# A change to a kernel

A Trainium2 kernel in raw Bass for eight cores. Each change is traced through the code before it is run; then its result is given, and at the end why.

## The inputs

From the reference program:

~~~python
kernel_name = 'mk_macaron_d1_jaxref_1024_02a5f0'
def setup_inputs(seed: int = 0):
    np.random.seed(seed)
    _w = jnp.asarray
    def _L0_attn_setup():
        import jax, jax.numpy as jnp
        import numpy as np
        D_MODEL = 1024
        N_HEADS = 16
        HEAD_DIM = D_MODEL // N_HEADS
        key = jax.random.key(seed)
        ks = jax.random.split(key, 9)
        B, T = (2, 2048)
        s = 1.0 / np.sqrt(D_MODEL)
        x = jax.random.normal(ks[0], (B, T, D_MODEL), dtype=jnp.float32)
        Wq = jax.random.uniform(ks[1], (D_MODEL, D_MODEL), jnp.float32, -s, s)
        bq = jax.random.uniform(ks[2], (D_MODEL,), jnp.float32, -s, s)
        Wk = jax.random.uniform(ks[3], (D_MODEL, D_MODEL), jnp.float32, -s, s)
        bk = jax.random.uniform(ks[4], (D_MODEL,), jnp.float32, -s, s)
        Wv = jax.random.uniform(ks[5], (D_MODEL, D_MODEL), jnp.float32, -s, s)
        bv = jax.random.uniform(ks[6], (D_MODEL,), jnp.float32, -s, s)
        Wp = jax.random.uniform(ks[7], (D_MODEL, D_MODEL), jnp.float32, -s, s)
        bp = jax.random.uniform(ks[8], (D_MODEL,), jnp.float32, -s, s)
        return {'x': x, 'Wq': Wq, 'bq': bq, 'Wk': Wk, 'bk': bk, 'Wv': Wv, 'bv': bv, 'Wp': Wp, 'bp': bp}
    _L0_attn_in = _L0_attn_setup()
    def _L0_ffn_setup():
        import jax, jax.numpy as jnp
        import numpy as np
        E = 8
        K = 2
        D = 1024
        B, N = (4, 4096)
        DC = 512
        key = jax.random.key(seed)
        ks = jax.random.split(key, 6)
        x = jax.random.normal(ks[0], (B, N, D), jnp.float32)
        cond = jax.random.normal(ks[1], (B, N, DC), jnp.float32)
        mask = jnp.ones((B, N), jnp.float32)
        W_shared = jax.random.normal(ks[2], (D, D), jnp.float32) * 0.02
        W_expert = jax.random.normal(ks[3], (D, D), jnp.float32) * 0.02
        W_gate = jax.random.normal(ks[4], (D, E - 1), jnp.float32) * 0.02
        bias = jnp.zeros((D,), jnp.float32)
        return dict(x=x, cond=cond, mask=mask, W_shared=W_shared, W_expert=W_expert, W_gate=W_gate, bias=bias)
    _L0_ffn_in = _L0_ffn_setup()
    _d = {
        "L0_attn_x": _L0_attn_in["x"],
        "L0_attn_Wq": _L0_attn_in["Wq"],
        "L0_attn_bq": _L0_attn_in["bq"],
        "L0_attn_Wk": _L0_attn_in["Wk"],
        "L0_attn_bk": _L0_attn_in["bk"],
        "L0_attn_Wv": _L0_attn_in["Wv"],
        "L0_attn_bv": _L0_attn_in["bv"],
        "L0_attn_Wp": _L0_attn_in["Wp"],
        "L0_attn_bp": _L0_attn_in["bp"],
        "L0_ffn_cond": _L0_ffn_in["cond"],
        "L0_ffn_mask": _L0_ffn_in["mask"],
        "L0_ffn_W_shared": _L0_ffn_in["W_shared"],
        "L0_ffn_W_expert": _L0_ffn_in["W_expert"],
        "L0_ffn_W_gate": _L0_ffn_in["W_gate"],
        "L0_ffn_bias": _L0_ffn_in["bias"],
    }
    _x0 = _d["L0_attn_x"]
    _d["L0_attn_x"] = jax.random.normal(jax.random.fold_in(jax.random.key(seed), 1), (16, 2048, 1024), dtype=_x0.dtype)
    del _x0
    return _d
~~~

## The kernel

This version passes the check below. Parts that the changes do not touch are left out, as marked.

~~~python
import contextlib
import numpy as np
import concourse.bass as bass
import concourse.mybir as mybir
from concourse.bass_utils import run_bass_kernel_spmd
F32 = mybir.dt.float32
BF16 = mybir.dt.bfloat16
AF = mybir.ActivationFunctionType
ALU = mybir.AluOpType
AX = mybir.AxisListType
D = 1024
SEQ = 2048
NSEQ = 2
NCHUNK = 8
NTILE = 32
DCN = 8
HPN = 8
EPS = 1e-5
SCALE = 0.125
BOUND = -0.55 * SCALE
NXA = 6
NXC = 12
NXN = 4
NQK = 4
NVT = 3
NST = 6
QUADS = [(i // 4, i % 4, hp, j, i * HPN + hp) for i in range(NCHUNK) for hp in range(HPN)
         for j in range(0, 4 * (i % 4) + 4, 2)]
NQUAD = len(QUADS)
NUNIT = NCHUNK * HPN
START = [0] * (NUNIT + 1)
DIAG = [0] * (NQUAD + 1)
for _k, _q in enumerate(QUADS):
    START[_q[4] + 1] = _k + 1
    DIAG[_k + 1] = DIAG[_k] + (_q[3] >= 4 * _q[1])
LAG = 2
RING = 10240
LOC, PRED = [], []
for _u in range(NUNIT):
# ... lines 40 to 47 left out
    PRED.append(_best[0])
def is_end(k):
    return 0 <= k < NQUAD and k + 1 == START[QUADS[k][4] + 1]
def is_diag(k):
    return 0 <= k < NQUAD and DIAG[k + 1] > DIAG[k]
def is_full(k):
    return 0 <= k < NQUAD and QUADS[k][3] < 4 * QUADS[k][1]
FULL = [0] * (NQUAD + 1)
for _k in range(NQUAD):
    FULL[_k + 1] = FULL[_k] + is_full(_k)
def k_off(c, j):
    return max(0, j - 4 * c) * 128
WSLOT = [j % 14 for j in range(32)] + [4, 5, 6, 7, 8, 9, 0, 1] + [7, 8, 9, 8, 9, 9, 14, 15]
WUSE = [sum(WSLOT[i] == WSLOT[j] for i in range(j)) for j in range(48)]
WPREV = [max([-1] + [i for i in range(j) if WSLOT[i] == WSLOT[j]]) for j in range(48)]
ON_POOL = (17, 19, 21, 23)
def ffn_order(l, i):
    out = []
    for t in range(4):
        for h in range(2):
            out.append(("f", l, 4 * i + t, h))
        if t:
            out.append(("sx", l, 4 * i + t - 1))
    out.append(("sx", l, 4 * i + 3))
    return out
def qkv_order(i):
    return ([("q", i, hp) for hp in range(HPN)] + [("k", i, hp) for hp in range(HPN)]
            + [("v", 4 * i + t, h) for t in range(4) for h in range(2)])
# ... lines 76 to 79 left out
    def one_cast():
        if cast:
            j = cast.pop(0)
            o.extend([("wc", j)] + [("wl", k) for k in range(40) if WPREV[k] == j])
    def ws(j):
        o.extend([("ws", j)] + [("wl", k) for k in range(40) if WPREV[k] == 2 * j or WPREV[k] == 2 * j + 1])
# ... lines 86 to 253 left out
HEAVY = ("q", "k", "v", "f", "p")
DIRECT = NUNIT - 2
def loaded_by(i):
    return min(HPN * i + HPN, DIRECT) - 1
def step_cols(k):
    c, j = QUADS[k][1], QUADS[k][3]
    return [512 - k_off(c, j + m) for m in range(2)]
def valued(k):
    if k >= NQUAD:
        return [k - LAG]
    m = k - START[QUADS[k][4]]
    if m < 2:
        return [k - LAG] if k >= LAG else []
    return [] if m % 2 else [k - LAG, k - LAG + 1]
def scalar_work(k):
    w = sum(250 + 1.68 * n for n in step_cols(k)) if k < NQUAD else 0
    return w + 1230 * is_end(k - LAG - 1)
def tensor_work(k):
    n = 0.42 * sum(step_cols(k)) if k < NQUAD else 0
    v = valued(k)
    return 240 + n + 120 * bool(v) + 0.62 * sum(sum(step_cols(q)) for q in v)
MATMUL = 213
NDC = 8
def make_order():
# ... lines 278 to 281 left out
    def loads():
        nonlocal loaded
        while loaded < NUNIT and START[loaded + 1] <= avail and START[PRED[loaded] + 1] <= max(0, k - LAG):
            out.append(("al", loaded))
            loaded += 1
    heavy = [e[0] in HEAVY for e in other]
    first = other.index(("v", 3, 1))
    end = len(other) - 1
# ... lines 290 to 293 left out
    total = sum(heavy[first + 1:end + 1])
    ready = [sum(heavy[first + 1:other.index(("v", 4 * i + 3, 1)) + 1]) + 6 for i in range(NCHUNK)]
    elapsed = need = 0
    ends, stores = [], []
    p = hold = wait = pend = 0
    def step():
        nonlocal k, elapsed, need
        out.append(("qd", k))
        v = k - LAG
        if is_end(v):
            out.append(("oe", QUADS[v][4]))
            ends.append(QUADS[v][4])
        if is_diag(k - 1):
            out.append(("mk", k - 1))
        if is_full(k - 1):
            out.append(("ps", k - 1))
        elapsed = tensor_work(k) + min(max(0, elapsed - need), 500)
        need = 2500
        if k < NQUAD:
            slow = 0
            for i in range(QUADS[k][4] // HPN, NCHUNK):
                until = ready[i + 1] if i + 1 < NCHUNK else total
                todo = range(k, START[HPN * (i + 1)])
                ahead = max(1, until - p) * NDC * MATMUL + sum(tensor_work(q) for q in todo)
                slow = max(slow, ahead / sum(scalar_work(q) for q in todo))
            need = scalar_work(k) * slow
        k += 1
        loads()
    def spread():
        u = ends.pop(0)
        out.append(("bc", u))
        stores.append([u, 2])
    for n, e in enumerate(other):
        if e[0] == "ol":
            while loaded_by(e[1]) not in stored:
                if ends:
                    spread()
                elif stores:
                    u = stores.pop(0)[0]
                    out.append(("os", u))
                    stored.add(u)
# ... lines 335 to 339 left out
        if n > first:
# ... lines 341 to 346 left out
            for m in range(NDC):
                free = NQUAD <= k < NQUAD + LAG or k < avail and (hold < 0 or k < before)
                if ends:
                    if not m and elapsed >= 2400 and (not free or elapsed + 4 * MATMUL >= need):
                        spread()
                        if free:
                            step()
                elif free and elapsed >= need and m not in (1, NDC - 1):
# ... lines 355 to 365 left out
        if e[0] == "v" and e[1] % 4 == 3 and e[2] == 1:
            pend, wait = START[HPN * (e[1] // 4) + HPN], 2 if e[1] > 3 else 5
            hold, before = wait + 4, START[HPN * (e[1] // 4)]
    while ends or stores:
        if ends:
            spread()
        out.append(("os", stores.pop(0)[0]))
    return out
ORDER = make_order()
def by_dma(e):
    return e[0] == "t" and (e[1], e[2] // 4) not in ((0, 0), (0, 1), (1, 0), (2, NCHUNK - 1))
SHARED = {}
EARLY = [0] * 8
_uses = [0] * 8
_banks = (6, 7, 0, 1, 2, 3, 4)
_turn = 0
for _e in ORDER:
    if _e[0] == "pt":
        _e = _e[1]
    if _e == ("qd", 0):
        EARLY = list(_uses)
        _banks = (6, 7)
    elif _e == ("oe", NUNIT - 1):
        _banks = (6, 7, 0, 1, 2, 3, 4, 5)
    if _e[0] in ("bb", "t", "ga", "f", "q", "k", "v", "n", "b2", "bc", "p") and not by_dma(_e) and _e not in SHARED:
        _b = _banks[_turn % len(_banks)]
        _turn += 1
        SHARED[_e] = (_b, _uses[_b])
        _uses[_b] += 1
ATTENDED = {_e for _e in ORDER[ORDER.index(("oe", NUNIT - 1)):] if _e in SHARED}
ON_DVE = {("t", 0, 4), ("t", 0, 5)} | {("t", 1, _n) for _n in range(4)}
ON_ACT = {("a", 0, _n) for _n in range(4, 8)} | {("a", 1, _n) for _n in range(3)}
XNUSE = {}
for _e in ORDER:
    if _e[0] == "a":
        XNUSE[_e] = len(XNUSE)
XNENTRY = {v: k for k, v in XNUSE.items()}
TDMA = {}
for _e in ORDER:
# ... lines 405 to 407 left out
RCOUNT = {}
_n = [0, 0, 0]
for _e in ORDER:
    if _e[0] in ("r", "rt"):
# ... lines 412 to 414 left out
def x_home(n):
    return (n, 0) if n < 8 else ((n - 8) % NXA, (n - 8) // NXA + 1)
def qk_n(i, hp, is_k):
    return 16 * i + 8 * is_k + hp
def build_program():
    nc = bass.Bass("TRN2", target_bir_lowering=False, dynamic_dma_scratch_size=4096)
    x_in = nc.dram_tensor("x", [NSEQ * SEQ, D], F32, kind="ExternalInput").ap()
    out = nc.dram_tensor("out", [NSEQ * SEQ, D], F32, kind="ExternalOutput").ap()
    wts = nc.dram_tensor("wts", [2, 4, 128, D], F32, kind="ExternalInput").ap()
    wte = nc.dram_tensor("wte", [2, 4, 128, D], F32, kind="ExternalInput").ap()
    wtq = nc.dram_tensor("wtq", [D, D], F32, kind="ExternalInput").ap()
    wtk = nc.dram_tensor("wtk", [D, D], F32, kind="ExternalInput").ap()
    wtv = nc.dram_tensor("wtv", [D, D], F32, kind="ExternalInput").ap()
    wtp = nc.dram_tensor("wtp", [D, D], F32, kind="ExternalInput").ap()
    wg = nc.dram_tensor("wg", [128, DCN, 7], F32, kind="ExternalInput").ap()
    b_q = nc.dram_tensor("b_q", [128, DCN], F32, kind="ExternalInput").ap()
    b_k = nc.dram_tensor("b_k", [128, DCN], F32, kind="ExternalInput").ap()
    b_v = nc.dram_tensor("b_v", [1, D], F32, kind="ExternalInput").ap()
    b_p = nc.dram_tensor("b_p", [1, D], F32, kind="ExternalInput").ap()
    b_f = nc.dram_tensor("b_f", [1, D], F32, kind="ExternalInput").ap()
    x1d = nc.dram_tensor("x1d", [NTILE, 128, D], F32, kind="Internal").ap()
    qd = nc.dram_tensor("qd", [NSEQ, HPN, 128, SEQ], BF16, kind="Internal").ap()
    kd = nc.dram_tensor("kd", [NSEQ, HPN, 128, SEQ], BF16, kind="Internal").ap()
    vd = nc.dram_tensor("vd", [NSEQ, HPN, 128, 16, 128], BF16, kind="Internal").ap()
    od = nc.dram_tensor("od", [NCHUNK, HPN, 128, 512], BF16, kind="Internal").ap()
    with contextlib.ExitStack() as st:
        def sb(name, shape, dt):
            return st.enter_context(nc.sbuf_tensor(name, shape, dt))
        def sem(name):
            return st.enter_context(nc.semaphore(name))
        WF = sb("WF", [128, DCN, D], BF16)
        WP = sb("WP", [128, DCN, D], BF16)
        WQKV = sb("WQKV", [128, 3, DCN, D], BF16)
        WGT = sb("WGT", [128, DCN, 7], BF16)
        WGS = sb("WGS", [128, DCN, 7], F32)
        BQ = sb("BQ", [128, DCN], F32)
        BK = sb("BK", [128, DCN], F32)
        BV = sb("BV", [128, D], BF16)
        BP = sb("BP", [128, D], BF16)
        BF = sb("BF", [128, D], BF16)
        TRI = sb("TRI", [128, 128], BF16)
        IDE = sb("IDE", [128, 128], BF16)
        ONES = sb("ONES", [128, 128], BF16)
        SEL = sb("SEL", [128, 2, 128], BF16)
        BD = sb("BD", [128, 2, 32], BF16)
        ATT = sb("ATT", [128, NST * 2 * D], BF16)
        PT = sb("PT", [128, 2, 4, 512], BF16)
        OS = sb("OS", [128, 2, 512], F32)
        DSB = sb("DSB", [128, 2, 512], BF16)
        PSB = sb("PSB", [128, 4, 2, 512], BF16)
        RR = sb("RR", [128, 2, 512], F32)
        OTT = sb("OTT", [128, 2, 512], BF16)
        XC = sb("XC", [128, NXA, D], F32)
        XN = sb("XN", [128, NXN, D], BF16)
        XT1 = sb("XT1", [128, DCN, 512], BF16)
        XT2 = sb("XT2", [128, 2, DCN, 512], BF16)
        QKS = sb("QKS", [128, NQK, 512], BF16)
        SQ = sb("SQ", [128, 8, 512], BF16)
        VST = sb("VST", [128, NVT, D], BF16)
        BNS = sb("BNS", [128, 8, 12], F32)
        MV = sb("MV", [128, 3, 2, 4, 2], F32)
        LV = sb("LV", [128, 3, 4], F32)
        RS = sb("RS", [128, 3, 2, 4], F32)
        NGM = sb("NGM", [128, 4], F32)
        NMR = sb("NMR", [128, 4], F32)
        GM = sb("GM", [128, 4], F32)
        GD = sb("GD", [128, 4, 8], F32)
        GE = sb("GE", [128, 4, 8], F32)
        G8 = sb("G8", [128, 4, 8], F32)
        GT = sb("GT", [128, 4], F32)
        GR = sb("GR", [128, 4], F32)
        GW = sb("GW", [128, 4, 2], F32)
        GG = sb("GG", [128, 2, 4], F32)
        NQN = sb("NQN", [128, 2, NCHUNK], F32)
        NM = sb("NM", [128, 1], F32)
        NV = sb("NV", [128, 1], F32)
        DG = sb("DG", [128, 128], BF16)
        MB = sb("MB", [128, NCHUNK, 4, 2], F32)
        PS = st.enter_context(nc.psum_tensor("PS", [128, 8, 512], F32))
        S_BANK, O_BANK, D_BANK = 0, 4, 5
        XCC = WQKV[:, 1:3, :, :].bitcast(F32).rearrange("p a c f -> p (a c) f").rearrange(
            "p (n m) f -> p n (m f)", n=8)
        XP = PT[:, :, :, :].bitcast(F32).rearrange("p a b f -> p a (b f)")
        STG = ATT[:, :].bitcast(F32).rearrange("p (n f) -> p n f", n=NST)
        STP = WP[:, :, :].bitcast(F32).rearrange("p c f -> p (c f)").rearrange("p (n f) -> p n f", n=4)
        STV = WQKV[:, 2, :, :].bitcast(F32).rearrange("p c f -> p (c f)").rearrange("p (n f) -> p n f", n=4)
        ROWS = [RR[0:1, :, :].rearrange("p c f -> p (c f)"), OS[0:1, :, :].rearrange("p c f -> p (c f)"),
                SQ[0:1, 0:4, :].bitcast(F32).rearrange("p c f -> p (c f)")]
        CASTS = [DSB[0:1, :, :].rearrange("p c f -> p (c f)"), OTT[0:1, :, :].rearrange("p c f -> p (c f)"),
                 VST[0:1, 2, :]]
        BROAD = [BF, BV, BP]
        def piece(j):
            b = WSLOT[j]
            if b < NST:
                return STG[:, b, :]
            if b >= 14:
                return XC[:, b - 14, :]
            return STP[:, b - 6, :] if b < 10 else STV[:, b - 10, :]
        def xt(l, i):
            if l == 0 and i != 1:
                return XT1[:, :, :]
            return XT2[:, i % 2, :, :]
        def xtile(l, n):
            b = x_home(n)[0] if l < 2 else n % NXC
            if b < NXA:
                return XC[:, b, :]
            return XP[:, b - NXA, :] if l < 2 else XCC[:, b - NXA, :]
        def otc(i):
            return XT1[:, :, :] if i % 2 == 0 else WQKV[:, 0, :, 0:512]
        def qtile(u):
            return ATT[:, LOC[u][0]:LOC[u][0] + 512]
        def ktile(u):
            return ATT[:, LOC[u][0] + 512:(LOC[u][0] + LOC[u][1] + 512) // 2]
        def vtile(u):
            return ATT[:, (LOC[u][0] + LOC[u][1] + 512) // 2:LOC[u][1]]
        def ptile(k):
            if k % 3 < 2:
                return PT[:, k % 3, :, :]
            return ATT[:, RING:RING + 2048].rearrange("p (a f) -> p a f", a=4)
        def diagonal(p, off):
            q = p[:, :, off:off + 128].rearrange("p (m h) f -> p m h f", h=2)
            a = [list(d) for d in q.ap]
            a[1][0] += 128
            return bass.AP(tensor=q.tensor, offset=q.offset, ap=a)
        def sbank(e):
            return PS[:, SHARED[e][0], :]
        g_c = sem("g_const")
# ... lines 542 to 544 left out
        v_c = sem("v_const")
# ... lines 546 to 558 left out
        p_qk = sem("p_scores")
        p_pv = sem("p_values")
        p_ds = sem("p_sums")
        v_ch = sem("v_chain")
# ... lines 563 to 566 left out
        v_mk = sem("v_mask")
        v_ps = sem("v_pairsum")
        v_oe = sem("v_oevac")
        v_ds = sem("v_sums")
# ... lines 571 to 581 left out
        g_wc = sem("g_wcast")
        def filled(e, entry):
            b, m = SHARED[entry]
            e.wait_ge(p_sh[b], m + 1)
        def read_out(e, entry):
            b, m = SHARED[entry]
            e.wait_ge(r_sh[b], m + 1)
        def transposed(e, entry):
            if entry in TDMA:
                b, m = TDMA[entry]
                e.wait_ge(d_t[b], 16 * m)
            else:
                read_out(e, entry)
        def was_filled(instr, entry):
            instr.then_inc(p_sh[SHARED[entry][0]], 1)
        def was_read(instr, entry):
            instr.then_inc(r_sh[SHARED[entry][0]], 1)
        def old_tile_free(e, entry):
            l, n = entry[1], entry[2]
            i, t = divmod(n, 4)
            if t == 0 and l == 0 and i > 1:
                filled(e, ("f", 0, n - 1, 1))
            if t == 0 and l == 1 and i == 1:
                filled(e, ("f", 0, 7, 1))
            if t == 0 and l and i >= 2:
                filled(e, ("v", 4 * (i - 2) + 3, 1) if l == 1 else ("f", 1, 4 * (i - 2) + 3, 1))
            if t == 0 and l == 2 and i < 2:
                filled(e, ("v", NTILE - 1, 1))
            return xt(l, i)[:, :, t * 128:(t + 1) * 128]
        def summed(e, j):
            e.wait_ge(v_ws, j + 1 - 2 * (j > 5) - (j - 3) * (3 < j < 6))
            if j > 3:
                e.wait_ge(g_ws, min(2, j - 3))
        def sum_pieces(e, j):
            h, m = divmod(j, 4)
            a, b = 2 * j, 2 * j + 1
            for p in (a, b):
                e.wait_ge(d_wl[WSLOT[p]], 16 * (WUSE[p] + 1))
            return e.tensor_tensor(WF[:, 2 * m:2 * m + 2, h * 512:(h + 1) * 512],
                                   piece(a).rearrange("p (c f) -> p c f", c=2),
                                   piece(b).rearrange("p (c f) -> p c f", c=2), ALU.add)
        def cast(e, j):
            m = sum(p <= j for p in ON_POOL)
            if j - 15 - m:
                e.wait_ge(a_wc, j - 15 - m)
            if m:
                e.wait_ge(g_wc, m)
        def cast_piece(e, j, copy):
            w, dc = divmod(j - 16, 8)
            dst = WP[:, dc, :] if w == 3 else WQKV[:, w, dc, :]
            if j == 32 or j >= 40:
                cast(e, j - 1)
            e.wait_ge(d_wl[WSLOT[j]], 16 * (WUSE[j] + 1))
            return copy(dst, piece(j))
# ... lines 636 to 648 left out
        def store_qk(e, en):
            i, hp = en[1], en[2]
            m = qk_n(i, hp, en[0] == "k")
            dst = qd if en[0] == "q" else kd
            read_out(e, en)
            e.dma_start(out=dst[i // 4, hp, :, (i % 4) * 512:(i % 4 + 1) * 512],
                        in_=QKS[:, m % NQK, :]).then_inc(d_qk[m % NQK], 16)
        def store_v(e, en):
            m = en[1]
            read_out(e, ("v", m, 0))
            read_out(e, en)
            e.dma_start(out=vd[m // 16, :, :, m % 16, :].rearrange("h p f -> p h f"),
                        in_=VST[:, m % NVT, :].rearrange("p (h f) -> p h f", h=HPN)).then_inc(d_v[m % NVT], 16)
        def gpsimd_program(e):
            n = 0
            def const(instr):
                nonlocal n
                instr.then_inc(g_c, 1)
                n += 1
                e.wait_ge(g_c, n)
# ... lines 669 to 672 left out
            const(e.affine_select(out=IDE[:, :], in_=IDE[:, :], compare_op=ALU.not_equal,
                                  fill=1.0, base=0, pattern=[[-1, 128]], channel_multiplier=1))
            const(e.memset(ONES[:, :], 1.0))
            const(e.memset(SEL[:, :, :], 0.0))
            const(e.memset(SEL[0:64, 0, 0:64], 1.0 / 32))
            const(e.memset(SEL[64:128, 0, 64:128], 1.0 / 32))
            const(e.memset(SEL[0:32, 1, 0:64], 1.0 / 32))
            const(e.memset(SEL[64:96, 1, 64:128], 1.0 / 32))
            const(e.memset(BD[:, :, :], 0.0))
            for b in range(2):
                const(e.memset(BD[0:64, b, 2 * b:2 * b + 1], 1.0))
# ... lines 684 to 686 left out
            def add_bias(x, b):
                for f in range(0, D, 256):
                    i = e.tensor_tensor(x[:, f:f + 256], x[:, f:f + 256], b[:, f:f + 256], ALU.add)
                return i
            for en in ORDER:
# ... lines 692 to 719 left out
                elif en[0] == "bc":
# ... lines 721 to 728 left out
                    for h in range(2):
                        f = slice(256 * h, 256 * h + 256)
                        m = e.tensor_tensor(to[:, f], OS[:, u % 2, f], RR[:, u % 2, f], ALU.mult)
                    m.then_inc(g_ot, 1)
        G_CONST = 16
        def sync_program(e):
            for en in ORDER:
# ... lines 736 to 773 left out
                elif en[0] == "al":
# ... lines 775 to 785 left out
                    if PRED[u] >= 0:
                        e.wait_ge(p_pv, START[PRED[u] + 1])
                    w = (c + 1) * 512
                    e.dma_start(out=qtile(u), in_=qd[s, hp, :, c * 512:w]).then_inc(d_al[u % 4], 16)
                    e.dma_start(out=ktile(u), in_=kd[s, hp, :, 0:w]).then_inc(d_al[u % 4], 16)
                    e.dma_start(out=vtile(u).rearrange("p (j f) -> p j f", f=128),
                                in_=vd[s, hp, :, 0:4 * c + 4, :]).then_inc(d_al[u % 4], 16)
                elif en[0] == "t" and en in TDMA:
                    l, n = en[1], en[2]
# ... lines 795 to 798 left out
                elif en[0] == "os" and en[1] < DIRECT:
                    u = en[1]
                    e.wait_ge(g_ot, u + 1)
                    e.dma_start(out=od[u // HPN, u % HPN], in_=OTT[:, u % 2, :]).then_inc(d_os[u % 2], 16)
                elif en[0] == "ol":
                    i = en[1]
# ... lines 805 to 830 left out
        def tensor_program(e):
            e.wait_ge(g_c, G_CONST)
            after = set()
            def bank_free(en):
                b, m = SHARED[en]
                if m:
                    e.wait_ge(r_sh[b], m)
                if en in ATTENDED and b < S_BANK + 4 and b not in after:
                    e.wait_ge(a_ex, 2 * NQUAD)
                elif en in ATTENDED and b in (O_BANK, D_BANK) and b not in after:
                    e.wait_ge(v_oe, NUNIT)
                if en in ATTENDED:
                    after.add(b)
            def scores(k):
                s, c, hp, j, u = QUADS[k]
                q, kk = qtile(u), ktile(u)
                if k == START[u]:
                    e.wait_ge(d_al[u % 4], 48 * (u // 4 + 1))
                for m in range(2):
                    off = k_off(c, j + m)
                    if k:
                        e.wait_ge(a_ex, 2 * (k - 1) + m + 1)
                    else:
                        for h in range(2):
                            e.wait_ge(r_sh[S_BANK + 2 * m + h], EARLY[S_BANK + 2 * m + h])
                    for h in range(2):
                        i = e.matmul(PS[:, S_BANK + 2 * m + h, off:512],
                                     kk[64 * h:64 * h + 64, (j + m) * 128:(j + m + 1) * 128],
                                     q[64 * h:64 * h + 64, off:512],
                                     start=True, stop=True)
                    i.then_inc(p_qk, 1)
            def values(k):
                s, c, hp, j, u = QUADS[k]
                end = 4 * c + 3
                vv = vtile(u)
                e.wait_ge(a_ex, 2 * k + 2)
                if is_diag(k):
                    e.wait_ge(v_mk, DIAG[k + 1])
                if j == 0:
                    if u:
                        e.wait_ge(v_oe, u)
                    else:
                        e.wait_ge(r_sh[O_BANK], EARLY[O_BANK])
                for m in range(2):
                    off = k_off(c, j + m)
                    v = (j + m) * 128
                    for g in range(4):
                        i = e.matmul(PS[32 * g:32 * g + 32, O_BANK, off:512],
                                     vv[:, v + 32 * g:v + 32 * g + 32], ptile(k)[:, 2 * m + g // 2, off:512],
                                     start=(j + m == 0), stop=(j + m == end))
                if is_full(k):
                    i.then_inc(p_pv, 1)
                    return
                for m in range(2):
                    off = k_off(c, j + m)
                    for h in range(2):
                        g = 2 * h + (m if c else 0)
                        i = e.matmul(PS[32 * g:32 * g + 32, D_BANK, off:512], ONES[:, 0:32],
                                     ptile(k)[:, 2 * m + h, off:512],
                                     start=(j == 0 and c == 0 and m == 0),
                                     stop=(j + m >= end - (1 if c else 0)))
                i.then_inc(p_pv, 1)
            def sums(k):
                e.wait_ge(v_ps, FULL[k + 1])
                for h in range(2):
                    for q in (k - 1, k):
                        g = 2 * h + q % 2
                        i = e.matmul(PS[32 * g:32 * g + 32, D_BANK, :], ONES[:, 0:32], PSB[:, FULL[q] % 4, h, :],
                                     start=(QUADS[k - 1][3] == 0), stop=False)
                i.then_inc(p_ds, 1)
            done = {}
            late = []
            def product(en, upto):
                kind = en[0]
                begin = done.get(en, 0)
                done[en] = upto
                if not begin:
                    bank_free(en)
                if kind in ("q", "k"):
                    i, hp = en[1], en[2]
                    w = int(kind == "k")
                    if not begin and hp == 0:
                        for t in range(4):
                            transposed(e, ("t", 1, 4 * i + t))
                        if i == 0:
                            cast(e, 31 if w else 23)
                else:
                    n, h = en[-2], en[-1]
                    i, t = divmod(n, 4)
                if kind == "v" and n == 0 and h == 0 and not begin:
                    cast(e, 39)
                if kind == "p" and not begin:
                    if t == 0 and h == 0:
                        e.wait_ge(d_ol[i % 2], 16 * (i // 2 + 1))
                    if n == 0 and h == 0:
                        cast(e, 47)
                for dc in range(begin, upto):
                    if kind == "f":
                        if en[1] == 0 and n == 0 and dc % 2 == 0:
                            summed(e, 4 * h + dc // 2)
                        a = xt(2 * en[1], i)[:, dc, t * 128:(t + 1) * 128]
                        b = WF[:, dc, h * 512:(h + 1) * 512]
                    elif kind == "v":
                        a = XT2[:, i % 2, dc, t * 128:(t + 1) * 128]
                        b = WQKV[:, 2, dc, h * 512:(h + 1) * 512]
                    elif kind == "p":
                        if n == NTILE - 4 and h == 0 and dc >= DIRECT % HPN:
                            e.wait_ge(g_ot, NUNIT + dc - HPN + 1)
                        a = otc(i)[:, dc, t * 128:(t + 1) * 128]
                        b = WP[:, dc, h * 512:(h + 1) * 512]
                    else:
                        a = WQKV[:, w, dc, hp * 128:(hp + 1) * 128]
                        b = XT2[:, i % 2, dc, :]
                    m = e.matmul(sbank(en), a, b, start=(dc == 0), stop=(dc == DCN - 1))
                if upto == DCN:
                    was_filled(m, en)
            for en in ORDER:
                kind = en[0]
                if kind == "qd":
# ... lines 950 to 952 left out
                    if late and valued(k):
                        sums(late.pop())
                    for v in valued(k):
                        values(v)
                    if is_full(valued(k)[-1] if valued(k) else -1):
                        late.append(valued(k)[-1])
# ... lines 959 to 978 left out
                elif kind == "ga":
                    l, i = en[1], en[2]
                    x = xt(2 * l, i)
                    bank_free(en)
                    if l == 0 and i == 0:
                        e.wait_ge(v_c, 2)
# ... lines 985 to 1000 left out
                elif kind == "b2":
                    s = en[1]
                    bank_free(en)
                    e.wait_ge(v_dg, s + 1)
                    was_filled(e.matmul(sbank(en)[:, 0:128], ONES[:, :], DG[:, :], start=True, stop=True), en)
                elif kind == "bc":
                    u = en[1]
                    bank_free(en)
                    e.wait_ge(v_ds, u + 1)
                    was_filled(e.matmul(sbank(en), SEL[:, 0 if u // HPN % 4 else 1, :], DSB[:, u % 2, :],
                                        start=True, stop=True), en)
        def vector_program(e):
            nch = 0
            def step(instr):
                nonlocal nch
                instr.then_inc(v_ch, 1)
                nch += 1
                e.wait_ge(v_ch, nch)
            def half_stats(l, n, h):
                i, t = divmod(n, 4)
                b = n % 8
                m = e.bn_stats(BNS[:, b, 6 * h:6 * h + 6], xtile(l, n)[:, h * 512:(h + 1) * 512])
                if h:
                    step(m)
                    e.bn_aggr(MV[:, l, i % 2, t, :], BNS[:, b, :]).then_inc(v_s[l], 1)
            e.memset(PS[:, D_BANK, :], 0.0).then_inc(v_c, 1)
            for en in ORDER:
# ... lines 1028 to 1033 left out
                elif kind == "bc0":
                    e.wait_ge(d_g, 16)
                    e.tensor_copy(WGT[:, :, :], WGS[:, :, :]).then_inc(v_c, 1)
                elif kind == "s1":
                    read_out(e, ("f", 0) + en[1:])
# ... lines 1039 to 1126 left out
                elif kind == "ps":
                    k = en[1]
                    e.wait_ge(a_ex, 2 * k + 2)
                    if FULL[k] >= 4:
                        e.wait_ge(p_ds, FULL[k] // 2 - 1)
                    p = ptile(k)
                    e.tensor_tensor(PSB[:, FULL[k] % 4, :, :], p[:, 0:2, :], p[:, 2:4, :], ALU.add).then_inc(v_ps, 1)
                elif kind == "oe":
                    u = en[1]
                    e.wait_ge(p_pv, START[u + 1])
                    if u >= 2:
                        e.wait_ge(g_ot, u - 1)
                        filled(e, ("bc", u - 2))
                    e.tensor_copy(DSB[:, u % 2, :], PS[:, D_BANK, :]).then_inc(v_ds, 1)
                    e.tensor_copy(OS[:, u % 2, :], PS[:, O_BANK, :]).then_inc(v_oe, 1)
                elif kind == "p":
                    n, h = en[1], en[2]
# ... lines 1144 to 1149 left out
        def scalar_program(e):
            nch = 0
            for en in ORDER:
# ... lines 1153 to 1160 left out
                elif kind == "br":
                    r = en[1]
                    if r:
                        e.wait_ge(d_b, 16 * 4)
                        e.copy(CASTS[r], ROWS[r]).then_inc(a_br, 1)
                    else:
                        e.wait_ge(d_f, 16)
                        e.activation(CASTS[0], ROWS[0], AF.Copy, scale=0.5).then_inc(a_br, 1)
                elif kind == "bb":
                    r, h = en[1], en[2]
# ... lines 1171 to 1218 left out
                elif kind == "qd" and en[1] < NQUAD:
# ... lines 1220 to 1223 left out
                    for m in range(2):
# ... lines 1225 to 1230 left out
                        if k > LAG:
                            e.wait_ge(p_pv, k - LAG)
                        if k > LAG and FULL[k - LAG]:
                            e.wait_ge(v_ps, FULL[k - LAG])
                        e.activation(ptile(k)[:, 2 * m:2 * m + 2, off:512],
                                     PS[:, S_BANK + 2 * m:S_BANK + 2 * m + 2, off:512], AF.Exp,
                                     bias=MB[:, u // HPN, hp % 4, hp // 4:hp // 4 + 1], scale=SCALE).then_inc(a_ex, 1)
                elif kind == "bc":
                    u = en[1]
# ... lines 1240 to 1246 left out
        EPSC = EPS
# ... lines 1248 to 1254 left out
_NC_CACHE = {}
def _get_nc():
    if "nc" not in _NC_CACHE:
        _NC_CACHE["nc"] = build_program()
    return _NC_CACHE["nc"]
# ... lines 1260 to 1285 left out
def kernel(**inputs):
    return run_sharded(inputs["L0_attn_x"], inputs)
~~~

## The check

Each version is built for the chip and then run in the instruction-level simulator with its race detector on. The run must end, and the outputs must be finite and agree with the reference within bounds. A version can fail by a data race, a semaphore race, a deadlock, NaN or inf, wrong values, a read of memory that it has not written, or a refusal by the build. The simulator fills memory that was never written with NaN and refuses most reads of bytes that still belong to an earlier tile.

## Change 1, to the kernel above

~~~diff
--- before.py
+++ after.py
@@ -55,6 +55,12 @@
 FULL = [0] * (NQUAD + 1)
 for _k in range(NQUAD):
     FULL[_k + 1] = FULL[_k] + is_full(_k)
+def is_first_diag(k):
+    return is_diag(k) and not is_end(k)
+QUSE = []
+for _u in range(NUNIT):
+    _c = _u // HPN % 4
+    QUSE += [1 + sum(1 for _v in range(_u) if _v // HPN % 4)] * _c
 def k_off(c, j):
     return max(0, j - 4 * c) * 128
 WSLOT = [j % 14 for j in range(32)] + [4, 5, 6, 7, 8, 9, 0, 1] + [7, 8, 9, 8, 9, 9, 14, 15]
@@ -267,11 +273,13 @@
     return [] if m % 2 else [k - LAG, k - LAG + 1]
 def scalar_work(k):
     w = sum(250 + 1.68 * n for n in step_cols(k)) if k < NQUAD else 0
-    return w + 1230 * is_end(k - LAG - 1)
+    return w + 1230 * is_end(k - LAG)
 def tensor_work(k):
     n = 0.42 * sum(step_cols(k)) if k < NQUAD else 0
     v = valued(k)
-    return 240 + n + 120 * bool(v) + 0.62 * sum(sum(step_cols(q)) for q in v)
+    d = [q for q in v if is_diag(q)]
+    w = sum(216 * QUADS[q][1] for q in d if is_first_diag(q)) + sum(0.42 * sum(step_cols(q)) for q in d)
+    return 240 + n + 120 * bool(v) + 0.42 * sum(sum(step_cols(q)) for q in v) + w
 MATMUL = 213
 NDC = 8
 def make_order():
@@ -294,15 +302,16 @@
     total = sum(heavy[first + 1:end + 1])
     ready = [sum(heavy[first + 1:other.index(("v", 4 * i + 3, 1)) + 1]) + 6 for i in range(NCHUNK)]
     elapsed = need = 0
-    ends, stores = [], []
+    stores = []
     p = hold = wait = pend = 0
     def step():
         nonlocal k, elapsed, need
         out.append(("qd", k))
         v = k - LAG
         if is_end(v):
-            out.append(("oe", QUADS[v][4]))
-            ends.append(QUADS[v][4])
+            u = QUADS[v][4]
+            out.extend([("oe", u), ("bc", u)])
+            stores.append([u, 3])
         if is_diag(k - 1):
             out.append(("mk", k - 1))
         if is_full(k - 1):
@@ -319,16 +328,10 @@
             need = scalar_work(k) * slow
         k += 1
         loads()
-    def spread():
-        u = ends.pop(0)
-        out.append(("bc", u))
-        stores.append([u, 2])
     for n, e in enumerate(other):
         if e[0] == "ol":
             while loaded_by(e[1]) not in stored:
-                if ends:
-                    spread()
-                elif stores:
+                if stores:
                     u = stores.pop(0)[0]
                     out.append(("os", u))
                     stored.add(u)
@@ -346,12 +349,7 @@
                 loads()
             for m in range(NDC):
                 free = NQUAD <= k < NQUAD + LAG or k < avail and (hold < 0 or k < before)
-                if ends:
-                    if not m and elapsed >= 2400 and (not free or elapsed + 4 * MATMUL >= need):
-                        spread()
-                        if free:
-                            step()
-                elif free and elapsed >= need and m not in (1, NDC - 1):
+                if free and elapsed >= need and m not in (1, NDC - 1):
                     if m:
                         out.append(("pt", e, m))
                     step()
@@ -366,9 +364,7 @@
         if e[0] == "v" and e[1] % 4 == 3 and e[2] == 1:
             pend, wait = START[HPN * (e[1] // 4) + HPN], 2 if e[1] > 3 else 5
             hold, before = wait + 4, START[HPN * (e[1] // 4)]
-    while ends or stores:
-        if ends:
-            spread()
+    while stores:
         out.append(("os", stores.pop(0)[0]))
     return out
 ORDER = make_order()
@@ -377,16 +373,20 @@
 SHARED = {}
 EARLY = [0] * 8
 _uses = [0] * 8
-_banks = (6, 7, 0, 1, 2, 3, 4)
+_banks = (5, 6, 7, 0, 1, 2, 3, 4)
 _turn = 0
 for _e in ORDER:
     if _e[0] == "pt":
         _e = _e[1]
     if _e == ("qd", 0):
         EARLY = list(_uses)
-        _banks = (6, 7)
+        _banks = (5, 6, 7)
     elif _e == ("oe", NUNIT - 1):
-        _banks = (6, 7, 0, 1, 2, 3, 4, 5)
+        _banks = (5, 6, 7, 0, 1, 2, 3, 4)
+    if _e[0] == "qd":
+        for _q in valued(_e[1]):
+            if is_first_diag(_q):
+                _e = ("bc", QUADS[_q][4])
     if _e[0] in ("bb", "t", "ga", "f", "q", "k", "v", "n", "b2", "bc", "p") and not by_dma(_e) and _e not in SHARED:
         _b = _banks[_turn % len(_banks)]
         _turn += 1
@@ -455,13 +455,12 @@
         TRI = sb("TRI", [128, 128], BF16)
         IDE = sb("IDE", [128, 128], BF16)
         ONES = sb("ONES", [128, 128], BF16)
-        SEL = sb("SEL", [128, 2, 128], BF16)
         BD = sb("BD", [128, 2, 32], BF16)
         ATT = sb("ATT", [128, NST * 2 * D], BF16)
         PT = sb("PT", [128, 2, 4, 512], BF16)
         OS = sb("OS", [128, 2, 512], F32)
-        DSB = sb("DSB", [128, 2, 512], BF16)
-        PSB = sb("PSB", [128, 4, 2, 512], BF16)
+        PSB = sb("PSB", [128, 2, 512], BF16)
+        QSB = sb("QSB", [128, 4, 2, 512], BF16)
         RR = sb("RR", [128, 2, 512], F32)
         OTT = sb("OTT", [128, 2, 512], BF16)
         XC = sb("XC", [128, NXA, D], F32)
@@ -491,7 +490,7 @@
         DG = sb("DG", [128, 128], BF16)
         MB = sb("MB", [128, NCHUNK, 4, 2], F32)
         PS = st.enter_context(nc.psum_tensor("PS", [128, 8, 512], F32))
-        S_BANK, O_BANK, D_BANK = 0, 4, 5
+        S_BANK, O_BANK = 0, 4
         XCC = WQKV[:, 1:3, :, :].bitcast(F32).rearrange("p a c f -> p (a c) f").rearrange(
             "p (n m) f -> p n (m f)", n=8)
         XP = PT[:, :, :, :].bitcast(F32).rearrange("p a b f -> p a (b f)")
@@ -500,7 +499,7 @@
         STV = WQKV[:, 2, :, :].bitcast(F32).rearrange("p c f -> p (c f)").rearrange("p (n f) -> p n f", n=4)
         ROWS = [RR[0:1, :, :].rearrange("p c f -> p (c f)"), OS[0:1, :, :].rearrange("p c f -> p (c f)"),
                 SQ[0:1, 0:4, :].bitcast(F32).rearrange("p c f -> p (c f)")]
-        CASTS = [DSB[0:1, :, :].rearrange("p c f -> p (c f)"), OTT[0:1, :, :].rearrange("p c f -> p (c f)"),
+        CASTS = [PSB[0:1, :, :].rearrange("p c f -> p (c f)"), OTT[0:1, :, :].rearrange("p c f -> p (c f)"),
                  VST[0:1, 2, :]]
         BROAD = [BF, BV, BP]
         def piece(j):
@@ -558,6 +557,7 @@
         r_sh = [sem("r_sh%d" % i) for i in range(8)]
         p_qk = sem("p_scores")
         p_pv = sem("p_values")
+        p_ov = sem("p_output")
         p_ds = sem("p_sums")
         v_ch = sem("v_chain")
         v_ws = sem("v_wsum")
@@ -567,7 +567,7 @@
         v_mk = sem("v_mask")
         v_ps = sem("v_pairsum")
         v_oe = sem("v_oevac")
-        v_ds = sem("v_sums")
+        v_qs = sem("v_quadsum")
         v_dg = sem("v_diag")
         a_ch = sem("a_chain")
         a_wc = sem("a_wcast")
@@ -673,11 +673,6 @@
             const(e.affine_select(out=IDE[:, :], in_=IDE[:, :], compare_op=ALU.not_equal,
                                   fill=1.0, base=0, pattern=[[-1, 128]], channel_multiplier=1))
             const(e.memset(ONES[:, :], 1.0))
-            const(e.memset(SEL[:, :, :], 0.0))
-            const(e.memset(SEL[0:64, 0, 0:64], 1.0 / 32))
-            const(e.memset(SEL[64:128, 0, 64:128], 1.0 / 32))
-            const(e.memset(SEL[0:32, 1, 0:64], 1.0 / 32))
-            const(e.memset(SEL[64:96, 1, 64:128], 1.0 / 32))
             const(e.memset(BD[:, :, :], 0.0))
             for b in range(2):
                 const(e.memset(BD[0:64, b, 2 * b:2 * b + 1], 1.0))
@@ -730,7 +725,7 @@
                         f = slice(256 * h, 256 * h + 256)
                         m = e.tensor_tensor(to[:, f], OS[:, u % 2, f], RR[:, u % 2, f], ALU.mult)
                     m.then_inc(g_ot, 1)
-        G_CONST = 16
+        G_CONST = 11
         def sync_program(e):
             for en in ORDER:
                 if en[0] == "wl" and en[1] < 48:
@@ -837,7 +832,7 @@
                     e.wait_ge(r_sh[b], m)
                 if en in ATTENDED and b < S_BANK + 4 and b not in after:
                     e.wait_ge(a_ex, 2 * NQUAD)
-                elif en in ATTENDED and b in (O_BANK, D_BANK) and b not in after:
+                elif en in ATTENDED and b == O_BANK and b not in after:
                     e.wait_ge(v_oe, NUNIT)
                 if en in ATTENDED:
                     after.add(b)
@@ -880,26 +875,33 @@
                                      start=(j + m == 0), stop=(j + m == end))
                 if is_full(k):
                     i.then_inc(p_pv, 1)
-                    return
+                elif is_end(k):
+                    i.then_inc(p_ov, 1)
+            def sums(k):
+                s, c, hp, j, u = QUADS[k]
+                first = is_first_diag(k)
+                bank = sbank(("bc", u))
+                if first:
+                    bank_free(("bc", u))
+                    for q in range(c):
+                        n = FULL[START[u]] // 2 + q
+                        e.wait_ge(v_qs, n + 1)
+                        for g in range(4):
+                            i = e.matmul(bank[32 * g:32 * g + 32, :], ONES[:, 0:32], QSB[:, n % 4, g // 2, :],
+                                         start=(q == 0), stop=False)
+                    if c:
+                        i.then_inc(p_ds, 1)
                 for m in range(2):
                     off = k_off(c, j + m)
-                    for h in range(2):
-                        g = 2 * h + (m if c else 0)
-                        i = e.matmul(PS[32 * g:32 * g + 32, D_BANK, off:512], ONES[:, 0:32],
-                                     ptile(k)[:, 2 * m + h, off:512],
-                                     start=(j == 0 and c == 0 and m == 0),
-                                     stop=(j + m >= end - (1 if c else 0)))
-                i.then_inc(p_pv, 1)
-            def sums(k):
-                e.wait_ge(v_ps, FULL[k + 1])
-                for h in range(2):
-                    for q in (k - 1, k):
-                        g = 2 * h + q % 2
-                        i = e.matmul(PS[32 * g:32 * g + 32, D_BANK, :], ONES[:, 0:32], PSB[:, FULL[q] % 4, h, :],
-                                     start=(QUADS[k - 1][3] == 0), stop=False)
-                i.then_inc(p_ds, 1)
+                    for g in range(4):
+                        i = e.matmul(bank[32 * g:32 * g + 32, off:512], ONES[:, 0:32],
+                                     ptile(k)[:, 2 * m + g // 2, off:512],
+                                     start=(first and c == 0 and m == 0), stop=(not first and m == 1))
+                if first:
+                    i.then_inc(p_pv, 1)
+                else:
+                    was_filled(i, ("bc", u))
             done = {}
-            late = []
             def product(en, upto):
                 kind = en[0]
                 begin = done.get(en, 0)
@@ -950,12 +952,10 @@
                     k = en[1]
                     if k < NQUAD:
                         scores(k)
-                    if late and valued(k):
-                        sums(late.pop())
                     for v in valued(k):
                         values(v)
-                    if is_full(valued(k)[-1] if valued(k) else -1):
-                        late.append(valued(k)[-1])
+                        if is_diag(v):
+                            sums(v)
                 elif kind == "pt":
                     product(en[1], en[2])
                 elif kind in HEAVY:
@@ -981,7 +981,7 @@
                     x = xt(2 * l, i)
                     bank_free(en)
                     if l == 0 and i == 0:
-                        e.wait_ge(v_c, 2)
+                        e.wait_ge(v_c, 1)
                     for t in range(4):
                         transposed(e, ("t", 2 * l, 4 * i + t))
                         for dc in range(DCN):
@@ -1003,12 +1003,6 @@
                     bank_free(en)
                     e.wait_ge(v_dg, s + 1)
                     was_filled(e.matmul(sbank(en)[:, 0:128], ONES[:, :], DG[:, :], start=True, stop=True), en)
-                elif kind == "bc":
-                    u = en[1]
-                    bank_free(en)
-                    e.wait_ge(v_ds, u + 1)
-                    was_filled(e.matmul(sbank(en), SEL[:, 0 if u // HPN % 4 else 1, :], DSB[:, u % 2, :],
-                                        start=True, stop=True), en)
         def vector_program(e):
             nch = 0
             def step(instr):
@@ -1023,7 +1017,6 @@
                 if h:
                     step(m)
                     e.bn_aggr(MV[:, l, i % 2, t, :], BNS[:, b, :]).then_inc(v_s[l], 1)
-            e.memset(PS[:, D_BANK, :], 0.0).then_inc(v_c, 1)
             for en in ORDER:
                 kind = en[0]
                 if kind == "st":
@@ -1127,17 +1120,26 @@
                 elif kind == "ps":
                     k = en[1]
                     e.wait_ge(a_ex, 2 * k + 2)
-                    if FULL[k] >= 4:
-                        e.wait_ge(p_ds, FULL[k] // 2 - 1)
                     p = ptile(k)
-                    e.tensor_tensor(PSB[:, FULL[k] % 4, :, :], p[:, 0:2, :], p[:, 2:4, :], ALU.add).then_inc(v_ps, 1)
+                    q = FULL[k] // 2
+                    if FULL[k] % 2 == 0:
+                        if q >= 4:
+                            e.wait_ge(p_ds, QUSE[q - 4])
+                        to = QSB[:, q % 4, :, :]
+                    else:
+                        if q:
+                            e.wait_ge(v_qs, q)
+                        to = PSB[:, :, :]
+                    e.tensor_tensor(to, p[:, 0:2, :], p[:, 2:4, :], ALU.add).then_inc(v_ps, 1)
+                    if FULL[k] % 2:
+                        e.wait_ge(v_ps, FULL[k] + 1)
+                        e.tensor_tensor(QSB[:, q % 4, :, :], QSB[:, q % 4, :, :], PSB[:, :, :],
+                                        ALU.add).then_inc(v_qs, 1)
                 elif kind == "oe":
                     u = en[1]
-                    e.wait_ge(p_pv, START[u + 1])
+                    e.wait_ge(p_ov, u + 1)
                     if u >= 2:
                         e.wait_ge(g_ot, u - 1)
-                        filled(e, ("bc", u - 2))
-                    e.tensor_copy(DSB[:, u % 2, :], PS[:, D_BANK, :]).then_inc(v_ds, 1)
                     e.tensor_copy(OS[:, u % 2, :], PS[:, O_BANK, :]).then_inc(v_oe, 1)
                 elif kind == "p":
                     n, h = en[1], en[2]
~~~

### Trace

1. The hunks, in the diff's order.
- `is_first_diag`, `QUSE`: a predicate, and a list with one entry per pair of full quads.
- `scalar_work`, `tensor_work`: pacing estimates.
- `make_order`: `spread` and `ends` go; `("oe", u), ("bc", u)` come together after the `qd` that values a unit's last quad.
- `SHARED`: bank 5 joins the pool; `("bc", u)` takes its bank at the `qd` that values a first diagonal quad.
- SBUF: `SEL` and `DSB` go, `PSB` shrinks to [128,2,512], `QSB` [128,4,2,512] is new; `D_BANK` goes; `CASTS[0]` becomes a row of `PSB`.
- Semaphores: `p_ov` and `v_qs` are new, `v_ds` goes; `G_CONST` 16 to 11; `v_c` wait 2 to 1.
- Tensor: `values` increments `p_pv` on full quads and `p_ov` on ends; `sums` now does every denominator; the old `bc` matmul goes.
- Vector: the memset of bank 5 goes, `ps` makes pair sums, `oe` waits on `p_ov`.

2. Space and constants. Per partition, `SEL` frees 512 bytes and `DSB` 2048, `PSB` goes from 8192 to 2048 and `QSB` adds 8192, so the total falls by 512 bytes. Five `const(...)` memsets of `SEL` were removed and 16 − 5 = 11. The `v_c` memset is gone, leaving the `WGT` copy, which matches `e.wait_ge(v_c, 1)`.

3. Does the new denominator have the right value? Before, `SEL` at 1/32 folded the 32-row groups of `DSB` into 64-row head blocks. Now group `g` takes `ptile(k)[:, 2 * m + g // 2, off:512]`, or `QSB[:, n % 4, g // 2, :]` for pair sums, against `ONES[:, 0:32]`. Groups 0 and 1 hold the whole sum for head 0, groups 2 and 3 for head 1, already broadcast over 32 rows each. This matches the `vv[:, v + 32 * g:...]` layout of the output.

4. Start flags in the `bc` bank. For c = 0, `start=(first and c == 0 and m == 0)` is true at offset 0 over all 512 columns. For c > 0, `start=(q == 0)` covers 512 columns too. Each `g` starts in its own 32-partition quadrant, and the Trainium skill's PSUM page gives the zero region as bank times written quadrants, so one group does not clear another's bits. The accumulation is sound.

5. `QSB` and `PSB` reuse. A unit has 2c full quads, hence c pairs, and `FULL[START[u]] // 2 + q` is their global index. The even quad writes `QSB[q % 4]` after `p_ds >= QUSE[q - 4]`; `p_ds` rises once per unit with c > 0, which is how `QUSE` counts. The odd quad waits `v_qs >= q` before rewriting `PSB`, and `v_ps >= FULL[k] + 1` before the in-place add. On Vector the skill says program order does not make a read after write safe; that `v_ps` wait closes it. Operands are BF16 in SBUF.

6. Which quads increment which semaphore? Before, `values` gave `p_pv` exactly one increment per quad: the full branch did it, and the diagonal branch ended with `i.then_inc(p_pv, 1)`. Now:
- full quad: `values` increments `p_pv`;
- first diagonal quad: `values` increments nothing, then `sums` does `if first: i.then_inc(p_pv, 1)`;
- end quad: `values` does `elif is_end(k): i.then_inc(p_ov, 1)`, and `sums` takes the else branch, `was_filled(i, ("bc", u))`, which is `p_sh`.
So an end quad adds nothing to `p_pv`. A unit of 2c + 2 quads now yields 2c + 1 increments.

7. Do the waiters on `p_pv` count that way? The vector `oe` was moved to `p_ov >= u + 1`. The scalar `qd` has no hunk and still reads `if k > LAG: e.wait_ge(p_pv, k - LAG)`, a count of all quads. The `al` load likewise keeps `e.wait_ge(p_pv, START[PRED[u] + 1])`. Both count every quad, so the deficit has to be run by hand.

8. First trips. Chunk 0 has c = 0, so units are quads (0,1), (2,3), (4,5); even quads are first diagonals and odd quads are ends. `valued(k)` gives [k − 2] for k from 2 to 6, since m is 0 or 1.
- `qd` 2: scores(2), values(0), sums(0): `p_pv` = 1.
- `qd` 3: scores(3) after exp 2 (`a_ex` 5, 6); values(1) gives `p_ov` = 1; sums(1) increments `p_sh`; `p_pv` stays 1. Exp 3 waits `p_pv >= 1`, met.
- `qd` 4: scores(4) waits `a_ex >= 7, 8`, met by exp 3. Values(2) and sums(2): `p_pv` = 2. Exp 4 waits `p_pv >= 2`, which is met only here, one quad late.
- `qd` 5: scores(5) waits `a_ex >= 9, 10`, met by exp 4. Values(3) and sums(3): `p_pv` stays 2.
- Exp 5 waits `p_pv >= 3`. The next increment is in sums(4).
- `qd` 6: scores(6) comes first in the tensor stream and waits `a_ex >= 2 * 5 + 0 + 1 = 11`. Exps 0 to 4 give 10; the eleventh is exp 5.

9. Is there any escape? Sums(4) is called in the same `qd` 6, after `scores(k)`. The tensor stream is held by its semaphore wait and cannot reach sums(4); the scalar stream is held at exp 5. Each wait needs the other. The semaphore is advanced only by the tensor engine's `values` and `sums`; the old version's one increment per quad matched every wait, so no omitted unchanged line can be supplying the missing one without having overcounted before. Pacing does not matter: the cycle holds wherever `make_order` places the `qd` entries, parts of which are left out.

10. Remaining places. The `bc` bank stays open from a first diagonal `qd` to the next `qd`. With a pool of three, a third shared use started between them would wait on `r_sh` for a bank whose `bc` is not yet filled, a second possible standstill. The count depends on omitted `make_order` lines and stays open. Bank 5 at the tail is covered by `r_sh` in `bank_free`, since it is an ordinary shared bank now.

11. Does anything fail before quad 5? `CASTS[0]` in `PSB` is written by the scalar `br` in the prologue, and the first `PSB` write by `ps` needs c = 1, after chunk 0's 16 quads. The first `bc` on its bank waits through `bank_free`. Nothing earlier in the printed lines goes wrong.

12. Weighing. The missing `p_pv` increment on end quads is certain on every schedule and bites at the third attention unit, before any pair sum exists. The bank-pool standstill of step 10 is only possible. The forecast is a run that stops with scalar at exp 5 and tensor at scores(6).

Verdict before the run: it deadlocks (chance of passing: 3 in 100).

### Result

The version deadlocked.

~~~text
DeadlockException: Deadlock detected!
simulate(): machine quiescent with 5 timeline(s) still parked — deadlock:
  Core 0: ACT waits for PE, PE waits for ACT.
  Core 0: ACT is stuck at I-15140 (EventSemaphore, just before kernel.py:1237): p_values (Sem197) is 2 and must be >= 3. PE I-1040 (Matmult, kernel.py:897) would add 1, but comes 45 instructions after I-995, where PE is stuck; 253 more instructions would add to it.
  Core 0: PE is stuck at I-995 (EventSemaphore, just before kernel.py:946): r_sh6 (Sem194) is 12 and must be >= 13. ACT I-15146 (Activation, kernel.py:1246) would add 1, but comes 6 instructions after I-15140, where ACT is stuck; 135 more instructions would add to it.
  Core 0: PL is stuck at I-19819 (EventSemaphore, just before kernel.py:726): a_recip (Sem222) is 1 and must be >= 2. ACT I-15148 (Activation, kernel.py:1248) would add 1, but comes 8 instructions after I-15140, where ACT is stuck; 62 more instructions would add to it.
  Core 0: DVE is stuck at I-11648 (EventSemaphore, just before kernel.py:1095): p_sh6 (Sem186) is 13 and must be >= 14. PE I-1003 (Matmult, kernel.py:946) would add 1, but comes 8 instructions after I-995, where PE is stuck; 134 more instructions would add to it.
  Core 0: SP is stuck at I-18327 (EventSemaphore, just before kernel.py:784): p_values (Sem197) is 2 and must be >= 4. PE I-1040 (Matmult, kernel.py:897) would add 1, but comes 45 instructions after I-995, where PE is stuck; 253 more instructions would add to it.
~~~

## Trying a fix

Steps 6 to 8 found it: end quads skip `p_pv`, so ACT's exp 5 sees 2 of 3 and SP's `al` 2 of 4. PE stops at a product on `r_sh6`, not scores(6). Both waiters need matching counts. Step 10's open `bc` bank must also be skipped by later uses.

~~~diff
--- before.py
+++ after.py
@@ -376,4 +376,5 @@
 _banks = (5, 6, 7, 0, 1, 2, 3, 4)
 _turn = 0
+_held = None
 for _e in ORDER:
     if _e[0] == "pt":
@@ -384,4 +385,6 @@
     elif _e == ("oe", NUNIT - 1):
         _banks = (5, 6, 7, 0, 1, 2, 3, 4)
+    if _e[0] == "bc":
+        _held = None
     if _e[0] == "qd":
         for _q in valued(_e[1]):
@@ -389,5 +392,9 @@
                 _e = ("bc", QUADS[_q][4])
     if _e[0] in ("bb", "t", "ga", "f", "q", "k", "v", "n", "b2", "bc", "p") and not by_dma(_e) and _e not in SHARED:
+        while _banks[_turn % len(_banks)] == _held:
+            _turn += 1
         _b = _banks[_turn % len(_banks)]
+        if _e[0] == "bc":
+            _held = _b
         _turn += 1
         SHARED[_e] = (_b, _uses[_b])
@@ -780,5 +787,5 @@
                         cast(e, 39)
                     if PRED[u] >= 0:
-                        e.wait_ge(p_pv, START[PRED[u] + 1])
+                        e.wait_ge(p_ov, PRED[u] + 1)
                     w = (c + 1) * 512
                     e.dma_start(out=qtile(u), in_=qd[s, hp, :, c * 512:w]).then_inc(d_al[u % 4], 16)
@@ -1232,5 +1239,8 @@
                             e.wait_ge(d_x1[7], 16)
                         if k > LAG:
-                            e.wait_ge(p_pv, k - LAG)
+                            r = k - LAG - 1
+                            e.wait_ge(p_pv, r + 1 - QUADS[r][4] - is_end(r))
+                            if is_end(r):
+                                filled(e, ("bc", QUADS[r][4]))
                         if k > LAG and FULL[k - LAG]:
                             e.wait_ge(v_ps, FULL[k - LAG])
~~~

Exp 5 now asks `p_pv` for 2, and exp 4 asks the filled `bc` bank, which covers the end quad's reads of its `ptile`. The load waits on `p_ov`, after the last read of `vtile`. `_held` keeps other uses off an open `bc` bank, so tensor cannot wait for a read that needs its own later fill. A left-out wait on `p_pv`, or a reuse formerly ordered by the old sums, is the remaining risk. Chance of passing: 72 in 100.

The patched version passed the check.

The run confirms that the two changed waits and the bank hold pass together; the patched version was not run on a chip. The waits cure the fault by matching the count. "must also be skipped" is unproven: no message shows step 10's standstill, and its reach rests on left-out `make_order` lines. No other printed wait on `p_pv` remains.

## Why change 1 failed

The rule comes from the code: a wait must ask for a count that its producer can reach before the producer itself needs the waiter, and that is reached only when the awaited work is done. Before the change, `values` gave `p_pv` one increment for every quad, so a quad's index plus one served as its count in both waiters. Splitting off the ends broke that. A chip would hang too (not run): the Trainium skill's page Debugging Trainium Hangs names unsatisfiable semaphore waits as a usual cause.

The trace in hindsight. The forecast was right, by the right cause. Steps 6 to 8 decided it, and they hold. Steps 9 and 12 are false on where PE stops: "The tensor stream is held by its semaphore wait" (at scores(6)) and "tensor at scores(6)". PE was held earlier, at a product's bank wait, and the read of bank 6 that it needed is ACT's, behind exp 5. The `a_ex` wait of scores(6) would have blocked it as well. Step 10 left the three-bank pool open, resting on left-out `make_order` lines. The patched version skips a held `bc` bank, so its pass does not show whether that standstill would have come.

To carry over. When a change splits one completion semaphore into several, recount every remaining waiter, including those in lines the diff leaves alone, against the increments that the semaphore still gets, and give the work that moved to another semaphore a wait there where a reuse depends on it.
